# A change to a kernel

A Trainium2 kernel in raw Bass. Each change is traced through the code before it is run; then its result is given, and at the end why.

## The reference

~~~python
import numpy as np
import jax
import jax.numpy as jnp
def _softmax(x, axis=-1):
    return jax.nn.softmax(x, axis=axis)
def _gelu(x):
    return jax.nn.gelu(x, approximate=True)
def _silu(x):
    return jax.nn.silu(x)
def _sigmoid(x):
    return jax.nn.sigmoid(x)
def _layernorm(x, axis=-1, eps=1e-05):
    m = jnp.mean(x, axis=axis, keepdims=True)
    v = jnp.var(x, axis=axis, keepdims=True)
    return (x - m) / jnp.sqrt(v + eps)
def _scatter_add(tgt, idx, src, axis=0):
    return tgt.at[idx].add(src)
def _segment_sum(src, seg, n):
    return jax.ops.segment_sum(src, seg, n)
kernel_name = 'mk_rec_standalone_d1_rec_r8_f1486a'
def setup_inputs(seed: int=0):
    np.random.seed(seed)
    _w = jnp.asarray
    def _rec_inputs():
        import jax
        import jax.numpy as jnp
        _rk = jax.random.key(seed)
        r_feature = -0.0002422 + 0.999987 * jax.random.normal(jax.random.fold_in(_rk, 1), (2048, 200, 64), jnp.float32)
        return r_feature
    r_feature = _rec_inputs()
    def _L0_rec_setup():
        import jax, jax.numpy as jnp
        import numpy as np
        B, F, E = (256, 200, 64)
        key = jax.random.key(seed)
        k1, k2 = jax.random.split(key)
        feature = jax.random.normal(k1, (B, F, E), dtype=jnp.float32)
        weight = 0.01 * jax.random.normal(k2, (F, E, E), dtype=jnp.float32)
        return {'feature': feature, 'weight': weight}
    _L0_rec_all = _L0_rec_setup()
    _L0_rec_in = {k: v for k, v in _L0_rec_all.items() if k in ('weight',)}
    del _L0_rec_all
    return {'r_feature': r_feature, 'L0_rec_weight': _L0_rec_in['weight']}
def reference(r_feature, L0_rec_weight):
    import jax
    import jax.numpy as jnp
    def _L0_rec_ref(feature, weight):
        import jax, jax.numpy as jnp
        import numpy as np
        B, F, E = (256, 200, 64)
        bilinear = jnp.einsum('bie,ied->bid', feature, weight)
        out = jnp.einsum('bid,bjd->bij', bilinear, feature)
        return out
    y = _L0_rec_ref(r_feature, L0_rec_weight)
    return y
_drawn_inputs = setup_inputs
def setup_inputs(seed=0):
    import zlib
    import numpy as np
    out = dict(_drawn_inputs(seed))
    spreads = {}
    factors = {}
    for name, (base, spread) in spreads.items():
        noise = np.random.default_rng([zlib.crc32(name.encode()), seed]).standard_normal(out[name].shape)
        drawn = base * np.exp(spread * noise) if base else spread * noise
        out[name] = jnp.asarray(drawn.astype(out[name].dtype))
    for name, factor in factors.items():
        out[name] = (out[name] * factor).astype(out[name].dtype)
    return out
~~~

## The kernel

This version passes the check below.

~~~python
from contextlib import ExitStack
import concourse.bass as bass
from concourse import mybir
from concourse.alu_op_type import AluOpType as ALU
F32 = mybir.dt.float32
def feature_interaction(nc, feature, weight, out):
    B, F, E = feature.shape
    NB = 128
    BLOCKS = B // NB
    FH = F // 2
    GROUP = 8
    GROUPS = [GROUP] * (FH // GROUP) + [FH % GROUP]
    NG = len(GROUPS)
    XSLOTS = 5
    PB = 2
    SETS_B = NB // PB
    TILES = 3
    OSLOTS = 6
    XTSLOTS = 2
    FA = FH // 16 * 16
    AHEAD = 2
    assert 2 * E == 128 and B % NB == 0 and FH % GROUP and NG % 2 == 1
    assert PB * F <= 512 and OSLOTS % 2 == 0 and SETS_B % TILES == 1
    feature_v = feature.rearrange("b f e -> b (f e)")
    weight_v = weight.rearrange("(m h) e d -> h e m d", h=2)
    out_v = out.rearrange("b (m h) j -> m b (h j)", h=2)
    ctx = ExitStack()
    with ctx:
        def sbuf(name, shape):
            return ctx.enter_context(nc.sbuf_tensor(name, shape, F32))
        def sem(name):
            return ctx.enter_context(nc.semaphore(name))
        w = sbuf("w", [128, FH, E])
        ident = sbuf("ident", [128, 128])
        x = sbuf("x", [128, XSLOTS, 2 * GROUP * E])
        xt = sbuf("xt", [128, XTSLOTS, GROUP * NB])
        ft = sbuf("ft", [128, NB, F + 1])
        bl = sbuf("bl", [128, NB, FH])
        staging = sbuf("staging", [FH, OSLOTS, PB, 2, F])
        ps = [ctx.enter_context(nc.psum_tensor(f"ps{q}", [128, 2, 512], F32)) for q in range(4)]
        transpose_tile = [ps[3][:].rearrange("p a c -> p (a c)"), ps[2][:].rearrange("p a c -> p (a c)")]
        bilinear_tile = [ps[0][:].rearrange("p a c -> p (a c)"), ps[1][:].rearrange("p a c -> p (a c)")]
        w_loaded = [sem(f"w_loaded{g}") for g in range(NG)]
        x_loaded = [sem(f"x_loaded{i}") for i in range(XSLOTS)]
        ident_zero = sem("ident_zero")
        ident_ready = sem("ident_ready")
        transposed = sem("transposed")
        spread = sem("spread")
        swapped = sem("swapped")
        bilinear_done = sem("bilinear_done")
        bl_stored = sem("bl_stored")
        scores_done = sem("scores_done")
        staged_act = sem("staged_act")
        staged_dve = sem("staged_dve")
        out_written = [sem(f"out_written{i}") for i in range(OSLOTS)]
        rest_written = [sem(f"rest_written{i}") for i in range(OSLOTS // 2)]
        block = ctx.enter_context(nc.Block())
        def wait_staged(engine, n, s):
            if s % 2 == 0:
                engine.wait_ge(staged_act, n * (SETS_B // 2) + s // 2 + 1)
            else:
                engine.wait_ge(staged_dve, n * (SETS_B // 2) + s // 2 + 1)
        @block.sync
        def _(sp):
            def load_x(n, g):
                at = n * NG + g
                if at >= XSLOTS:
                    sp.wait_ge(transposed, at - XSLOTS + 1)
                size = 2 * E * GROUPS[g]
                sp.dma_start(x[:, at % XSLOTS, 0:size],
                             feature_v[n * NB:(n + 1) * NB, 2 * E * GROUP * g:2 * E * GROUP * g + size]
                             ).then_inc(x_loaded[at % XSLOTS], 16)
            def load_w(g):
                ms = slice(GROUP * g, GROUP * g + GROUPS[g])
                for h in range(2):
                    sp.dma_start(w[64 * h:64 * h + 64, ms, :], weight_v[h, :, ms, :]).then_inc(w_loaded[g], 16)
            def store(n, s):
                slot = (n * SETS_B + s) % OSLOTS
                wait_staged(sp, n, s)
                sp.dma_start(out_v[0:FA, n * NB + PB * s:n * NB + PB * (s + 1), :], staging[0:FA, slot]
                             ).then_inc(out_written[slot], 16)
                if s % 2:
                    wait_staged(sp, n, s - 1)
                    sp.dma_start(out_v[FA:FH, n * NB + PB * (s - 1):n * NB + PB * (s + 1), :],
                                 staging[FA:FH, slot - 1:slot + 1].rearrange("p s b h j -> p (s b) (h j)")
                                 ).then_inc(rest_written[slot // 2], 16)
            for g in range(XSLOTS):
                load_x(0, g)
                load_w(g)
            for n in range(BLOCKS):
                for g in range(NG):
                    if n == 0 and g + XSLOTS < NG:
                        load_w(g + XSLOTS)
                    if n * NG + g + XSLOTS < BLOCKS * NG:
                        load_x((n * NG + g + XSLOTS) // NG, (g + XSLOTS) % NG)
                for s in range(SETS_B):
                    store(n, s)
            for slot in range(OSLOTS):
                uses = (BLOCKS * SETS_B - slot + OSLOTS - 1) // OSLOTS
                sp.wait_ge(out_written[slot], 16 * uses)
                if slot % 2:
                    sp.wait_ge(rest_written[slot // 2], 16 * uses)
        @block.gpsimd
        def _(pool):
            nc.gpsimd.memset(ident[:], 0.0).then_inc(ident_zero, 1)
            pool.wait_ge(ident_zero, 1)
            nc.gpsimd.affine_select(out=ident[:], in_=ident[:], compare_op=ALU.not_equal, fill=1.0,
                                    base=0, pattern=[[-1, 128]], channel_multiplier=1
                                    ).then_inc(ident_ready, 1)
        @block.tensor
        def _(pe):
            def transposes(n, g):
                at = n * NG + g
                pe.wait_ge(x_loaded[at % XSLOTS], 16 * (at // XSLOTS + 1))
                if g >= 2:
                    pe.wait_ge(spread, n * NG + g - 1)
                elif g == 1 and n:
                    wait_staged(pe, n - 1, SETS_B - 2)
                for c in range(GROUPS[g]):
                    last = nc.tensor.transpose(transpose_tile[g % 2][:, NB * c:NB * (c + 1)],
                                               x[:, at % XSLOTS, 2 * E * c:2 * E * (c + 1)], ident[:])
                last.then_inc(transposed, 1)
            def bilinear(n, g):
                pe.wait_ge(spread, n * NG + g + 1)
                if n == 0:
                    pe.wait_ge(w_loaded[g], 32)
                if g >= 2:
                    pe.wait_ge(bl_stored, n * NG + g - 1)
                elif n:
                    wait_staged(pe, n - 1, SETS_B - 1 if g == 0 else SETS_B - 3)
                for c in range(GROUPS[g]):
                    m = GROUP * g + c
                    for h in range(2):
                        last = nc.tensor.matmul(bilinear_tile[g % 2][64 * h:64 * h + 64, NB * c:NB * (c + 1)],
                                                w[64 * h:64 * h + 64, m, :],
                                                xt[64 * h:64 * h + 64, (n * NG + g) % XTSLOTS, NB * c:NB * (c + 1)],
                                                start=True, stop=True)
                last.then_inc(bilinear_done, 1)
            def scores(n, s):
                if s == 0:
                    pe.wait_ge(swapped, (n + 1) * NG)
                    pe.wait_ge(bl_stored, (n + 1) * NG)
                if s >= TILES:
                    wait_staged(pe, n, s - TILES)
                for b in range(PB):
                    for h in range(2):
                        last = nc.tensor.matmul(ps[s % TILES][0:FH, h, F * b:F * (b + 1)],
                                                bl[64 * h:64 * h + 64, PB * s + b, :],
                                                ft[64 * h:64 * h + 64, PB * s + b, 1 - h:1 - h + F],
                                                start=True, stop=True)
                last.then_inc(scores_done, 1)
            pe.wait_ge(ident_ready, 1)
            for g in range(AHEAD):
                transposes(0, g)
            for n in range(BLOCKS):
                for g in range(NG):
                    bilinear(n, g)
                    if g + AHEAD < NG:
                        transposes(n, g + AHEAD)
                for s in range(SETS_B):
                    scores(n, s)
                if n + 1 < BLOCKS:
                    for g in range(AHEAD):
                        transposes(n + 1, g)
        def stage(engine, copy, staged, n, s):
            slot = (n * SETS_B + s) % OSLOTS
            engine.wait_ge(scores_done, n * SETS_B + s + 1)
            used = (n * SETS_B + s) // OSLOTS
            if used:
                engine.wait_ge(out_written[slot], 16 * used)
                engine.wait_ge(rest_written[slot // 2], 16 * used)
            copy(staging[:, slot, :, :, :].rearrange("p b h j -> p h b j"),
                 ps[s % TILES][0:FH, :, 0:PB * F].rearrange("p h (b j) -> p h b j", j=F)
                 ).then_inc(staged, 1)
        @block.scalar
        def _(act):
            def spread_out(n, g):
                at = n * NG + g
                act.wait_ge(transposed, at + 1)
                if at >= XTSLOTS:
                    act.wait_ge(bilinear_done, at - XTSLOTS + 1)
                    act.wait_ge(swapped, at - XTSLOTS + 1)
                nc.scalar.copy(xt[:, at % XTSLOTS, 0:NB * GROUPS[g]],
                               transpose_tile[g % 2][:, 0:NB * GROUPS[g]]).then_inc(spread, 1)
            def store_bl(n, g):
                act.wait_ge(bilinear_done, n * NG + g + 1)
                if g == 0 and n:
                    act.wait_ge(scores_done, n * SETS_B)
                pairs = bilinear_tile[g % 2][:, 0:NB * GROUPS[g]].rearrange("p (c b) -> p b c", b=NB)
                nc.scalar.copy(bl[:, :, GROUP * g:GROUP * g + GROUPS[g]], pairs).then_inc(bl_stored, 1)
            for n in range(BLOCKS):
                spread_out(n, 0)
                spread_out(n, 1)
                for g in range(NG):
                    store_bl(n, g)
                    if g + 2 < NG:
                        spread_out(n, g + 2)
                for s in range(0, SETS_B, 2):
                    stage(act, nc.scalar.copy, staged_act, n, s)
        @block.vector
        def _(dve):
            def swap(n, g):
                at = n * NG + g
                dve.wait_ge(spread, at + 1)
                if g == 0 and n:
                    dve.wait_ge(scores_done, n * SETS_B)
                lo, size = 2 * GROUP * g, 2 * GROUPS[g]
                pairs = xt[:, at % XTSLOTS, 0:NB * GROUPS[g]].rearrange("p (c b) -> p b c", b=NB)
                nc.vector.tensor_copy(ft[:, :, lo + 1:lo + size:2], pairs)
                nc.vector.tensor_copy(ft[64:128, :, lo:lo + size:2], pairs[0:64])
                nc.vector.tensor_copy(ft[0:64, :, lo + 2:lo + size + 1:2], pairs[64:128]).then_inc(swapped, 1)
            for n in range(BLOCKS):
                for g in range(NG):
                    swap(n, g)
                for s in range(1, SETS_B, 2):
                    stage(dve, nc.vector.tensor_copy, staged_dve, n, s)
def kernel(r_feature, L0_rec_weight):
    import numpy as np
    import concourse.bacc as bacc
    from concourse.bass_utils import run_bass_kernel_spmd
    nc = bacc.Bacc("TRN2", target_bir_lowering=False, num_devices=1, dynamic_dma_scratch_size=256)
    feature = np.ascontiguousarray(r_feature)
    weight = np.ascontiguousarray(L0_rec_weight)
    B, F, _ = feature.shape
    feature_dram = nc.dram_tensor("feature_dram", feature.shape, F32, kind="ExternalInput").ap()
    weight_dram = nc.dram_tensor("weight_dram", weight.shape, F32, kind="ExternalInput").ap()
    out_dram = nc.dram_tensor("out_dram", (B, F, F), F32, kind="ExternalOutput").ap()
    feature_interaction(nc, feature_dram, weight_dram, out_dram)
    done = run_bass_kernel_spmd(nc, [{"feature_dram": feature, "weight_dram": weight}], core_ids=[0])
    return done.results[0]["out_dram"]
~~~

## The check

Each version is built for the chip and then run in the instruction-level simulator with its race detector on. The run must end, and the outputs must be finite and agree with the reference within bounds. A version can fail by a data race, a semaphore race, a deadlock, NaN or inf, wrong values, a read of memory that it has not written, or a refusal by the build. The simulator fills memory that was never written with NaN and refuses most reads of bytes that still belong to an earlier tile.

## Change 1, to the kernel above

~~~diff
--- before.py
+++ after.py
@@ -8,22 +8,27 @@
     NB = 128
     BLOCKS = B // NB
     FH = F // 2
-    GROUP = 8
-    GROUPS = [GROUP] * (FH // GROUP) + [FH % GROUP]
-    NG = len(GROUPS)
-    XSLOTS = 5
+    C = 4
+    R = 4
+    NG = FH // C
+    QUADS = NB // R
     PB = 2
     SETS_B = NB // PB
+    XSLOTS = 6
     TILES = 3
-    OSLOTS = 6
-    XTSLOTS = 2
+    OSLOTS = 12
+    WSLOTS = 4
+    WG = 2
     FA = FH // 16 * 16
-    AHEAD = 2
-    assert 2 * E == 128 and B % NB == 0 and FH % GROUP and NG % 2 == 1
-    assert PB * F <= 512 and OSLOTS % 2 == 0 and SETS_B % TILES == 1
+    assert 2 * E == 128 and B % NB == 0 and FH % C == 0 and NG <= QUADS and R == 2 * PB
+    assert PB * F <= 512 and C * NB == 512 and OSLOTS % 2 == 0 and (BLOCKS * QUADS) % WSLOTS == 0
     feature_v = feature.rearrange("b f e -> b (f e)")
     weight_v = weight.rearrange("(m h) e d -> h e m d", h=2)
     out_v = out.rearrange("b (m h) j -> m b (h j)", h=2)
+    weighed_at = {t * 7 // 6: t for t in range(NG)}
+    transposed_at = {k: t + 1 for k, t in weighed_at.items() if t + 1 < NG}
+    transposed_at[QUADS - 1] = NG
+    assert len(weighed_at) == NG and max(weighed_at) < QUADS - 2 and all(k >= t for k, t in weighed_at.items())
     ctx = ExitStack()
     with ctx:
         def sbuf(name, shape):
@@ -32,69 +37,86 @@
             return ctx.enter_context(nc.semaphore(name))
         w = sbuf("w", [128, FH, E])
         ident = sbuf("ident", [128, 128])
-        x = sbuf("x", [128, XSLOTS, 2 * GROUP * E])
-        xt = sbuf("xt", [128, XTSLOTS, GROUP * NB])
-        ft = sbuf("ft", [128, NB, F + 1])
-        bl = sbuf("bl", [128, NB, FH])
+        x = sbuf("x", [128, XSLOTS, 2 * C * E])
+        xt = sbuf("xt", [128, QUADS, QUADS, C, R])
+        bl = sbuf("bl", [128, NB, NB])
+        win = sbuf("win", [128, WSLOTS, R, F + 1])
         staging = sbuf("staging", [FH, OSLOTS, PB, 2, F])
-        ps = [ctx.enter_context(nc.psum_tensor(f"ps{q}", [128, 2, 512], F32)) for q in range(4)]
-        transpose_tile = [ps[3][:].rearrange("p a c -> p (a c)"), ps[2][:].rearrange("p a c -> p (a c)")]
-        bilinear_tile = [ps[0][:].rearrange("p a c -> p (a c)"), ps[1][:].rearrange("p a c -> p (a c)")]
-        w_loaded = [sem(f"w_loaded{g}") for g in range(NG)]
+        ps = [ctx.enter_context(nc.psum_tensor(f"ps{q}", [128, 2, 512], F32)) for q in range(TILES)]
+        tp = ctx.enter_context(nc.psum_tensor("tp", [128, 512], F32))
+        bp = ctx.enter_context(nc.psum_tensor("bp", [128, 512], F32))
+        tp_first = [tp[:], ps[0][:, 0, :], ps[0][:, 1, :]]
+        bp_first = [bp[:], ps[1][:, 0, :], ps[1][:, 1, :]]
+        w_loaded = [sem(f"w_loaded{i}") for i in range((NG + WG - 1) // WG)]
         x_loaded = [sem(f"x_loaded{i}") for i in range(XSLOTS)]
         ident_zero = sem("ident_zero")
         ident_ready = sem("ident_ready")
         transposed = sem("transposed")
-        spread = sem("spread")
-        swapped = sem("swapped")
+        xt_stored = sem("xt_stored")
         bilinear_done = sem("bilinear_done")
         bl_stored = sem("bl_stored")
+        own_filled = sem("own_filled")
+        win_filled = sem("win_filled")
         scores_done = sem("scores_done")
         staged_act = sem("staged_act")
         staged_dve = sem("staged_dve")
         out_written = [sem(f"out_written{i}") for i in range(OSLOTS)]
         rest_written = [sem(f"rest_written{i}") for i in range(OSLOTS // 2)]
         block = ctx.enter_context(nc.Block())
-        def wait_staged(engine, n, s):
+        def transpose_tile(n, t):
+            return tp_first[t % 3] if n == 0 else tp[:]
+        def bilinear_tile(n, t):
+            return bp_first[t % 3] if n == 0 else bp[:]
+        def group_of_xt(n, t):
+            return xt[:, t, :, :, :] if n % 2 == 0 else xt[:, :, t, :, :]
+        def quad_of_xt(n, k):
+            return xt[:, 0:NG, k, :, :] if n % 2 == 0 else xt[:, k, 0:NG, :, :]
+        def group_of_bl(n, t):
+            if n % 2 == 0:
+                return bl[:, C * t:C * (t + 1), :]
+            return bl[:, :, C * t:C * (t + 1)].rearrange("p b c -> p c b")
+        def rows_of_bl(n, b):
+            return bl[:, 0:FH, b] if n % 2 == 0 else bl[:, b, 0:FH]
+        def wait_staged(engine, s):
             if s % 2 == 0:
-                engine.wait_ge(staged_act, n * (SETS_B // 2) + s // 2 + 1)
+                engine.wait_ge(staged_act, s // 2 + 1)
             else:
-                engine.wait_ge(staged_dve, n * (SETS_B // 2) + s // 2 + 1)
+                engine.wait_ge(staged_dve, s // 2 + 1)
         @block.sync
         def _(sp):
-            def load_x(n, g):
-                at = n * NG + g
+            def load_x(at):
+                n, t = at // NG, at % NG
                 if at >= XSLOTS:
                     sp.wait_ge(transposed, at - XSLOTS + 1)
-                size = 2 * E * GROUPS[g]
-                sp.dma_start(x[:, at % XSLOTS, 0:size],
-                             feature_v[n * NB:(n + 1) * NB, 2 * E * GROUP * g:2 * E * GROUP * g + size]
+                sp.dma_start(x[:, at % XSLOTS, :],
+                             feature_v[n * NB:(n + 1) * NB, 2 * C * E * t:2 * C * E * (t + 1)]
                              ).then_inc(x_loaded[at % XSLOTS], 16)
-            def load_w(g):
-                ms = slice(GROUP * g, GROUP * g + GROUPS[g])
+            def load_w(i):
+                ms = slice(WG * C * i, min(WG * C * (i + 1), FH))
                 for h in range(2):
-                    sp.dma_start(w[64 * h:64 * h + 64, ms, :], weight_v[h, :, ms, :]).then_inc(w_loaded[g], 16)
-            def store(n, s):
-                slot = (n * SETS_B + s) % OSLOTS
-                wait_staged(sp, n, s)
-                sp.dma_start(out_v[0:FA, n * NB + PB * s:n * NB + PB * (s + 1), :], staging[0:FA, slot]
+                    sp.dma_start(w[64 * h:64 * h + 64, ms, :], weight_v[h, :, ms, :]).then_inc(w_loaded[i], 16)
+            def store(s):
+                slot = s % OSLOTS
+                wait_staged(sp, s)
+                sp.dma_start(out_v[0:FA, PB * s:PB * (s + 1), :], staging[0:FA, slot]
                              ).then_inc(out_written[slot], 16)
                 if s % 2:
-                    wait_staged(sp, n, s - 1)
-                    sp.dma_start(out_v[FA:FH, n * NB + PB * (s - 1):n * NB + PB * (s + 1), :],
+                    wait_staged(sp, s - 1)
+                    sp.dma_start(out_v[FA:FH, PB * (s - 1):PB * (s + 1), :],
                                  staging[FA:FH, slot - 1:slot + 1].rearrange("p s b h j -> p (s b) (h j)")
                                  ).then_inc(rest_written[slot // 2], 16)
-            for g in range(XSLOTS):
-                load_x(0, g)
-                load_w(g)
+            for t in range(NG + XSLOTS):
+                if t % WG == 0 and t < NG:
+                    load_w(t // WG)
+                load_x(t)
             for n in range(BLOCKS):
-                for g in range(NG):
-                    if n == 0 and g + XSLOTS < NG:
-                        load_w(g + XSLOTS)
-                    if n * NG + g + XSLOTS < BLOCKS * NG:
-                        load_x((n * NG + g + XSLOTS) // NG, (g + XSLOTS) % NG)
-                for s in range(SETS_B):
-                    store(n, s)
+                for k in range(QUADS):
+                    store(n * SETS_B + 2 * k)
+                    store(n * SETS_B + 2 * k + 1)
+                    if k in transposed_at:
+                        at = (n + 1) * NG + transposed_at[k] + XSLOTS - 1
+                        if at < BLOCKS * NG:
+                            load_x(at)
             for slot in range(OSLOTS):
                 uses = (BLOCKS * SETS_B - slot + OSLOTS - 1) // OSLOTS
                 sp.wait_ge(out_written[slot], 16 * uses)
@@ -109,63 +131,70 @@
                                     ).then_inc(ident_ready, 1)
         @block.tensor
         def _(pe):
-            def transposes(n, g):
-                at = n * NG + g
+            def transposes(at):
+                n, t = at // NG, at % NG
                 pe.wait_ge(x_loaded[at % XSLOTS], 16 * (at // XSLOTS + 1))
-                if g >= 2:
-                    pe.wait_ge(spread, n * NG + g - 1)
-                elif g == 1 and n:
-                    wait_staged(pe, n - 1, SETS_B - 2)
-                for c in range(GROUPS[g]):
-                    last = nc.tensor.transpose(transpose_tile[g % 2][:, NB * c:NB * (c + 1)],
+                if n:
+                    pe.wait_ge(xt_stored, at)
+                elif t >= 3:
+                    pe.wait_ge(xt_stored, t - 2)
+                for c in range(C):
+                    last = nc.tensor.transpose(transpose_tile(n, t)[:, NB * c:NB * (c + 1)],
                                                x[:, at % XSLOTS, 2 * E * c:2 * E * (c + 1)], ident[:])
                 last.then_inc(transposed, 1)
-            def bilinear(n, g):
-                pe.wait_ge(spread, n * NG + g + 1)
+            def bilinear(n, t):
+                at = n * NG + t
+                pe.wait_ge(xt_stored, at + 1)
                 if n == 0:
-                    pe.wait_ge(w_loaded[g], 32)
-                if g >= 2:
-                    pe.wait_ge(bl_stored, n * NG + g - 1)
-                elif n:
-                    wait_staged(pe, n - 1, SETS_B - 1 if g == 0 else SETS_B - 3)
-                for c in range(GROUPS[g]):
-                    m = GROUP * g + c
+                    pe.wait_ge(w_loaded[t // WG], 32)
+                    if t >= 3:
+                        pe.wait_ge(bl_stored, t - 2)
+                else:
+                    pe.wait_ge(bl_stored, at)
+                features = group_of_xt(n, t)
+                for c in range(C):
                     for h in range(2):
-                        last = nc.tensor.matmul(bilinear_tile[g % 2][64 * h:64 * h + 64, NB * c:NB * (c + 1)],
-                                                w[64 * h:64 * h + 64, m, :],
-                                                xt[64 * h:64 * h + 64, (n * NG + g) % XTSLOTS, NB * c:NB * (c + 1)],
+                        last = nc.tensor.matmul(bilinear_tile(n, t)[64 * h:64 * h + 64, NB * c:NB * (c + 1)],
+                                                w[64 * h:64 * h + 64, C * t + c, :],
+                                                features[64 * h:64 * h + 64, :, c, :],
                                                 start=True, stop=True)
                 last.then_inc(bilinear_done, 1)
-            def scores(n, s):
-                if s == 0:
-                    pe.wait_ge(swapped, (n + 1) * NG)
+            def scores(n, k, i):
+                s = n * SETS_B + 2 * k + i
+                if k == 0 and i == 0:
                     pe.wait_ge(bl_stored, (n + 1) * NG)
+                if i == 0:
+                    pe.wait_ge(win_filled, n * QUADS + k + 1)
                 if s >= TILES:
-                    wait_staged(pe, n, s - TILES)
+                    wait_staged(pe, s - TILES)
                 for b in range(PB):
                     for h in range(2):
                         last = nc.tensor.matmul(ps[s % TILES][0:FH, h, F * b:F * (b + 1)],
-                                                bl[64 * h:64 * h + 64, PB * s + b, :],
-                                                ft[64 * h:64 * h + 64, PB * s + b, 1 - h:1 - h + F],
+                                                rows_of_bl(n, R * k + PB * i + b)[64 * h:64 * h + 64],
+                                                win[64 * h:64 * h + 64, (n * QUADS + k) % WSLOTS, PB * i + b,
+                                                    1 - h:1 - h + F],
                                                 start=True, stop=True)
                 last.then_inc(scores_done, 1)
             pe.wait_ge(ident_ready, 1)
-            for g in range(AHEAD):
-                transposes(0, g)
+            transposes(0)
+            transposes(1)
+            for t in range(NG):
+                if t + 2 < NG:
+                    transposes(t + 2)
+                bilinear(0, t)
+            transposes(NG)
             for n in range(BLOCKS):
-                for g in range(NG):
-                    bilinear(n, g)
-                    if g + AHEAD < NG:
-                        transposes(n, g + AHEAD)
-                for s in range(SETS_B):
-                    scores(n, s)
-                if n + 1 < BLOCKS:
-                    for g in range(AHEAD):
-                        transposes(n + 1, g)
-        def stage(engine, copy, staged, n, s):
-            slot = (n * SETS_B + s) % OSLOTS
-            engine.wait_ge(scores_done, n * SETS_B + s + 1)
-            used = (n * SETS_B + s) // OSLOTS
+                for k in range(QUADS):
+                    scores(n, k, 0)
+                    if k in transposed_at and (n + 1) * NG + transposed_at[k] < BLOCKS * NG:
+                        transposes((n + 1) * NG + transposed_at[k])
+                    scores(n, k, 1)
+                    if k in weighed_at and n + 1 < BLOCKS:
+                        bilinear(n + 1, weighed_at[k])
+        def stage(engine, copy, staged, s):
+            slot = s % OSLOTS
+            engine.wait_ge(scores_done, s + 1)
+            used = s // OSLOTS
             if used:
                 engine.wait_ge(out_written[slot], 16 * used)
                 engine.wait_ge(rest_written[slot // 2], 16 * used)
@@ -174,46 +203,63 @@
                  ).then_inc(staged, 1)
         @block.scalar
         def _(act):
-            def spread_out(n, g):
-                at = n * NG + g
+            def store_xt(at):
+                n, t = at // NG, at % NG
                 act.wait_ge(transposed, at + 1)
-                if at >= XTSLOTS:
-                    act.wait_ge(bilinear_done, at - XTSLOTS + 1)
-                    act.wait_ge(swapped, at - XTSLOTS + 1)
-                nc.scalar.copy(xt[:, at % XTSLOTS, 0:NB * GROUPS[g]],
-                               transpose_tile[g % 2][:, 0:NB * GROUPS[g]]).then_inc(spread, 1)
-            def store_bl(n, g):
-                act.wait_ge(bilinear_done, n * NG + g + 1)
-                if g == 0 and n:
-                    act.wait_ge(scores_done, n * SETS_B)
-                pairs = bilinear_tile[g % 2][:, 0:NB * GROUPS[g]].rearrange("p (c b) -> p b c", b=NB)
-                nc.scalar.copy(bl[:, :, GROUP * g:GROUP * g + GROUPS[g]], pairs).then_inc(bl_stored, 1)
+                if n:
+                    act.wait_ge(bilinear_done, n * NG)
+                    act.wait_ge(own_filled, (n - 1) * QUADS + t + 1)
+                nc.scalar.copy(group_of_xt(n, t),
+                               transpose_tile(n, t).rearrange("p (c k r) -> p k c r", c=C, r=R)
+                               ).then_inc(xt_stored, 1)
+            def store_bl(n, t):
+                act.wait_ge(bilinear_done, n * NG + t + 1)
+                if n:
+                    act.wait_ge(scores_done, (n - 1) * SETS_B + 2 * t + 2)
+                nc.scalar.copy(group_of_bl(n, t), bilinear_tile(n, t).rearrange("p (c b) -> p c b", c=C)
+                               ).then_inc(bl_stored, 1)
+            store_xt(0)
+            store_xt(1)
+            for t in range(NG):
+                if t + 2 < NG:
+                    store_xt(t + 2)
+                store_bl(0, t)
+            store_xt(NG)
             for n in range(BLOCKS):
-                spread_out(n, 0)
-                spread_out(n, 1)
-                for g in range(NG):
-                    store_bl(n, g)
-                    if g + 2 < NG:
-                        spread_out(n, g + 2)
-                for s in range(0, SETS_B, 2):
-                    stage(act, nc.scalar.copy, staged_act, n, s)
+                for k in range(QUADS):
+                    stage(act, nc.scalar.copy, staged_act, n * SETS_B + 2 * k)
+                    if k in transposed_at and (n + 1) * NG + transposed_at[k] < BLOCKS * NG:
+                        store_xt((n + 1) * NG + transposed_at[k])
+                    if k in weighed_at and n + 1 < BLOCKS:
+                        store_bl(n + 1, weighed_at[k])
         @block.vector
         def _(dve):
-            def swap(n, g):
-                at = n * NG + g
-                dve.wait_ge(spread, at + 1)
-                if g == 0 and n:
-                    dve.wait_ge(scores_done, n * SETS_B)
-                lo, size = 2 * GROUP * g, 2 * GROUPS[g]
-                pairs = xt[:, at % XTSLOTS, 0:NB * GROUPS[g]].rearrange("p (c b) -> p b c", b=NB)
-                nc.vector.tensor_copy(ft[:, :, lo + 1:lo + size:2], pairs)
-                nc.vector.tensor_copy(ft[64:128, :, lo:lo + size:2], pairs[0:64])
-                nc.vector.tensor_copy(ft[0:64, :, lo + 2:lo + size + 1:2], pairs[64:128]).then_inc(swapped, 1)
-            for n in range(BLOCKS):
-                for g in range(NG):
-                    swap(n, g)
-                for s in range(1, SETS_B, 2):
-                    stage(dve, nc.vector.tensor_copy, staged_dve, n, s)
+            def fill_own(q):
+                n, k = q // QUADS, q % QUADS
+                if k == 0:
+                    dve.wait_ge(xt_stored, (n + 1) * NG)
+                if q >= WSLOTS:
+                    dve.wait_ge(scores_done, 2 * (q - WSLOTS) + 2)
+                nc.vector.tensor_copy(win[:, q % WSLOTS, :, 1:F + 1:2].rearrange("p r (g c) -> p r g c", c=C),
+                                      quad_of_xt(n, k).rearrange("p g c r -> p r g c")
+                                      ).then_inc(own_filled, 1)
+            def fill_other(q):
+                dve.wait_ge(own_filled, q + 1)
+                slot = q % WSLOTS
+                nc.vector.tensor_copy(win[64:128, slot, :, 0:F:2], win[0:64, slot, :, 1:F + 1:2])
+                nc.vector.tensor_copy(win[0:64, slot, :, 2:F + 1:2], win[64:128, slot, :, 1:F + 1:2]
+                                      ).then_inc(win_filled, 1)
+            LAST = BLOCKS * QUADS
+            for q in range(WSLOTS - 1):
+                fill_own(q)
+                if q:
+                    fill_other(q - 1)
+            for q in range(LAST):
+                if q + WSLOTS - 1 < LAST:
+                    fill_own(q + WSLOTS - 1)
+                if q + WSLOTS - 2 < LAST:
+                    fill_other(q + WSLOTS - 2)
+                stage(dve, nc.vector.tensor_copy, staged_dve, 2 * q + 1)
 def kernel(r_feature, L0_rec_weight):
     import numpy as np
     import concourse.bacc as bacc
~~~

### Trace

1. Hunks in order.
 - Constants: C=4, R=4, NG=25, QUADS=32, XSLOTS=6, OSLOTS=12, WSLOTS=4, WG=2, plus the `weighed_at` and `transposed_at` schedules.
 - Buffers: `xt` grows to [32,32,4,4], `bl` to [128,128], `win` replaces `ft`, `staging` doubles; PSUM becomes three `ps` tiles plus `tp` and `bp`.
 - Helpers choose the `xt`/`bl` layout by parity of n; `wait_staged` takes a global s.
 - SP: `load_x(at)`, `load_w(i)`, `store(s)`.
 - PE: next-block transposes and bilinears are interleaved with scores.
 - ACT: `store_xt`, `store_bl`. DVE: `fill_own`, `fill_other`.

2. Space. Per partition: w 25600, ident 512, x 12288, xt 65536, bl 65536, win 12864, staging 38400, total 220736 bytes. The Trainium skill's SBUF page gives about 208 KiB usable with a full 16 KiB scratch, which this exceeds; with `dynamic_dma_scratch_size=256` out of 224 KiB active, about 8 KB remains. PSUM: 3×2 banks + 1 + 1 = 8, exactly all.

3. Schedules. `t * 7 // 6` gives 0,1,2,3,4,5,7,...,28: 25 distinct keys, max 28 < 30, k>=t. `transposed_at` has 0→1, 1→2, 5→6, 7→7, ..., 26→24, and 31→25. Over blocks the transposes run 25 (startup), 26..49, 50 at k=31, then 51..: consecutive. The asserts hold; (16·32)%4=0.

4. SP loads. Startup issues at=0..30; at=30 waits `transposed` >= 25, which PE's startup supplies without any store. Then n=0, k=0 loads 25+1+5=31, waiting for 26: index 25 was transposed in startup. The sequence continues to 399 and `at < BLOCKS * NG` stops it. Could PE lack a slice? Index 26 is used at k=0 and is already loaded; each load is issued five transposes before its use. Weights: `load_w(i)` at t=2i precedes load_x(2i), whose predecessor only waits for `transposed` t-6; bilinear t needs `w_loaded[t // WG]` at 32, from two DMAs. The last slice is 96..99. No cycle.

5. Startup PSUM. Transpose t uses bank t%3 of {tp, ps0.0, ps0.1} and for t>=3 waits `xt_stored` >= t-2, that is, store of t-3. Bilinear t mirrors this with `bl_stored`. Does scores s=0 meet an unread ps0? `transposes(NG)` waits `xt_stored` >= 25 beforehand, and s=0 waits `bl_stored` >= 25, which frees ps1 for s=1. ps2 was untouched. In the main phase tp is rewritten only after `pe.wait_ge(xt_stored, at)` and bp after `bl_stored` >= at. Every bank has one party at a time.

6. Two row tiles in one bank: bilinear h=0 and h=1 write partitions 0:64 and 64:128 of one bank, so different quadrants. Scores put h in different banks (`ps[...][0:FH, h, ...]`). No collision as the PSUM page defines it.

7. `xt` reuse. Block 1 group t writes `xt[:, :, t]`, which is block 0's quad t for every group row. Who still reads it? Bilinears of block 0: `bilinear_done` >= 25. DVE's quad t: `own_filled` >= t+1. Quads above t sit in other columns. Back to even: block 2 group 0 is stored at k=31 of block 0 and writes row 0, all 32 columns. Block 1's quad 0 is row 0; the wait is `own_filled` >= 33, implying block 0's quads 25..31, whose columns in row 0 are also overwritten, were read. `bilinear_done` >= 50 covers all block 1 bilinears, the last at k=28.

8. Can step 7's wait hang? fill_own(32) is issued on DVE at q=29, waiting `xt_stored` >= 50, reached by ACT at k=26, and `scores_done` >= 58, reached after PE k=28. ACT's k=26 store needs `own_filled` >= 25, filled by DVE at q=21. Besides their x loads (step 4), PE transposes before scores(k,1) wait only for stores made at earlier k. The order advances.

9. `bl` reuse. Block 1 group t writes `bl[:, :, 4t:4t+4]`, block 0's b columns of quad t; the wait is `scores_done` >= 2t+2. ACT reaches it after bilinear at k>=t, issued after scores(k,1). Block 0 reads `bl[:, 0:FH, b]`, block 1 `bl[:, b, 0:FH]`; all 100 m are written by 25 groups. Scores of a new block wait `bl_stored` >= (n+1)·25. Ordered and fully written.

10. `win` slots. fill_own(q) for q>=4 waits `scores_done` >= 2(q-4)+2, the last reader of that slot. At DVE trip q, fill_own(q+3) needs 2q scores, less than the stage that follows needs. fill_other waits `own_filled` q+1 for its read of same-engine data, as the Vector page requires. `win_filled` sits on the second copy only: does the first finish before it? Its input starts in quadrant 2 after an input in quadrant 0, and its output changes from quadrant 2 to 0; the held rule starts it only after earlier Vector instructions finish. PE waits `win_filled` n·32+k+1.

11. Values. Partition half h holds features 2m+h. Own goes to 1+2m; the upper half gets even features at 0:200:2, the lower gets odd ones at 2:201:2, 100 each. Reading 1-h to 1-h+200 gives feature j in order. The unwritten position 0 of the lower half and 200 of the upper are not read. fill_own's source strides are r 1, g 512 (odd block 16), c 4, and PSUM order c·128+4k+r matches `(c k r)`. Right for both parities.

12. Operands. The DVE and ACT patterns need at most three free dims plus partition. The new moving operand `features[..., :, c, :]` is [64,32,4] against an output of [64,128]: 128 elements each. The Trainium skill does not say whether matching free shapes are demanded by the builder; element counts agree, and the encoding allows two free dims. The stationary stride of 128 elements fits step_elem.

13. Stage and stores. s is global: tile s%3, `wait_staged(pe, s - TILES)`; slot s%12, `out_written` and `rest_written` at 16·(s//12). s=12 waits for the stores of 0 and of pair (0,1). Final uses: slot 0 has 86, slot 4 has 85; pairs agree since 1024 is even. The DRAM row PB·s is global. Final waits match.

14. Weighing. No fault was met. The riskiest access is the in-place `xt` overwrite in the other orientation, closed by `act.wait_ge(own_filled, (n - 1) * QUADS + t + 1)` with the `bilinear_done` wait. The residue is the builder's acceptance of the split moving operand. The forecast is a pass.

Verdict before the run: it passes the check (chance of passing: 84 in 100).

### Result

The version passed the check.

## Why change 1 passed

A near version failed with a data race:

~~~text
RaceCondition: Single-core race (core 0)
WRITE(xt) without proper synchronization with prior op READ(xt) which is PE instruction #829, but this WRITE is only synchronized with PE instructions through #828.
Prior Instruction I-5106 :  PE Matmult wait:S[bl_stored]>=49 out=[dt.float32@bp_set:[[512, 64], [1, 128]]] in=[dt.float32@xt_set+384:[[16384, 64], [512, 32], [1, 4]], dt.float32@w_set+6144:[[6400, 64], [1, 64]]] start_tensor_calc=True stop_tensor_calc=True tile_size=(64, 64) tile_position=(0, 0) 
[cut]
~~~

From that version to this one (the hunks that bear on the fault; 4 others are left out):

~~~diff
--- before.py
+++ after.py
@@ -26,6 +26,8 @@
     weight_v = weight.rearrange("(m h) e d -> h e m d", h=2)
     out_v = out.rearrange("b (m h) j -> m b (h j)", h=2)
-    group_at = {t * 7 // 6: t for t in range(NG)}
-    assert len(group_at) == NG and max(group_at) < QUADS - 2 and all(k >= t for k, t in group_at.items())
+    weighed_at = {t * 7 // 6: t for t in range(NG)}
+    transposed_at = {k: t + 1 for k, t in weighed_at.items() if t + 1 < NG}
+    transposed_at[QUADS - 1] = NG
+    assert len(weighed_at) == NG and max(weighed_at) < QUADS - 2 and all(k >= t for k, t in weighed_at.items())
     ctx = ExitStack()
     with ctx:
@@ -203,7 +204,9 @@
         @block.scalar
         def _(act):
-            def store_xt(n, t):
-                act.wait_ge(transposed, n * NG + t + 1)
+            def store_xt(at):
+                n, t = at // NG, at % NG
+                act.wait_ge(transposed, at + 1)
                 if n:
+                    act.wait_ge(bilinear_done, n * NG)
                     act.wait_ge(own_filled, (n - 1) * QUADS + t + 1)
                 nc.scalar.copy(group_of_xt(n, t),
@@ -216,19 +219,18 @@
                 nc.scalar.copy(group_of_bl(n, t), bilinear_tile(n, t).rearrange("p (c b) -> p c b", c=C)
                                ).then_inc(bl_stored, 1)
-            store_xt(0, 0)
-            store_xt(0, 1)
+            store_xt(0)
+            store_xt(1)
             for t in range(NG):
                 if t + 2 < NG:
-                    store_xt(0, t + 2)
+                    store_xt(t + 2)
                 store_bl(0, t)
-            store_xt(1, 0)
+            store_xt(NG)
             for n in range(BLOCKS):
                 for k in range(QUADS):
-                    at = (n + 1) * NG + group_at[k] if k in group_at else BLOCKS * NG
                     stage(act, nc.scalar.copy, staged_act, n * SETS_B + 2 * k)
-                    if at + 1 < BLOCKS * NG:
-                        store_xt((at + 1) // NG, (at + 1) % NG)
-                    if at < BLOCKS * NG:
-                        store_bl(n + 1, group_at[k])
+                    if k in transposed_at and (n + 1) * NG + transposed_at[k] < BLOCKS * NG:
+                        store_xt((n + 1) * NG + transposed_at[k])
+                    if k in weighed_at and n + 1 < BLOCKS:
+                        store_bl(n + 1, weighed_at[k])
         @block.vector
         def _(dve):
~~~

The pass could most easily have broken where `xt` is reused in the other orientation. An odd block's group t is stored into `xt[:, :, t, :, :]`, which crosses every row that the previous block's bilinears read; an even block's row crosses every column. Those readers sit on PE, the writer on ACT, so code order between them gives nothing: in raw Bass a semaphore must order them. The line that says so is `act.wait_ge(bilinear_done, n * NG)` in `store_xt`; `own_filled` is there for the DVE reader. In this version the wait on `transposed` gives the same order, because PE now issues each block's transposes after the previous block's last bilinear.

The near version lacks that line. Its message names a PE matmul reading `xt` from offset 384 with `[512, 32], [1, 4]`: column 24, all 32 rows, an odd block's last group. Its wait `bl_stored` >= 49 makes it block 1's bilinear t=24. The message as printed does not name the writer, but it must be the store of index 50, block 2's row 0: ACT's later stores follow the `store_bl` of that bilinear. There the near version issued `store_xt((at + 1) // NG, (at + 1) % NG)` in the trip that also stored the result of t=24, ahead of that `store_bl`, and waited only for `transposed` and `own_filled`. This version adds the wait and also moves index 50 to `transposed_at[QUADS - 1] = NG`, behind all 50 bilinears: the last is at k=28, the store at k=31.

The trace in hindsight. The forecast was right. Steps 7 and 14 decided it: both name the overwrite of `xt` and the pair of waits, and step 7 checks `bilinear_done` >= 50 against the k=28 bilinear, which the near version's race confirms as the real risk.

Step 8's numbers hold on a recount: ACT's k=26 store is index 49, t=24, so it needs `own_filled` >= 25, and DVE issues fill_own(24) at q=21. 

Step 12 left open whether the builder takes a [32,4] moving operand against 128 output columns; the near version's printed instruction and this pass show that it does. Step 10's reliance on the held rule for the two copies is not settled for the chip.

To carry over. When a buffer is reused in a transposed layout, check that each overwriting store waits on every engine that still reads any row or column it crosses, and that the schedule issues those readers before the store so that the wait can be met.
